# A change to a kernel

A Trainium2 kernel in raw Bass. Each change is traced through the code before it is run; then its result is given, and at the end why.

## The inputs

The reference program's inputs, by name, type and shape:

~~~text
x: float32 [16, 256, 512]
ctx_2048: float32 [16, 256, 512]
L0_attn_ln_gamma: float32 [512]
L0_attn_ln_beta: float32 [512]
L0_attn_W_in: float32 [1536, 512]
L0_attn_b_in: float32 [1536]
L0_attn_short_w: float32 [1536, 3]
L0_attn_short_b: float32 [1536]
L0_attn_k: float32 [512, 1024]
L0_attn_conv_bias: float32 [512]
L0_attn_W_out: float32 [512, 512]
L0_attn_b_out: float32 [512]
L0_xattn_ssm_kernel: float32 [32, 512]
L0_xattn_D: float32 [32]
L0_ffn_w1: float32 [2048, 512]
L0_ffn_w2: float32 [512, 2048]
~~~

## The kernel

This version passes the check below. Parts that the changes do not touch are left out, as marked.

~~~python
from contextlib import ExitStack
import concourse.bass as bass
from concourse import mybir
ALU = mybir.AluOpType
ACT = mybir.ActivationFunctionType
AX_X = mybir.AxisListType.X
F32 = mybir.dt.float32
F16 = mybir.dt.float16
BF16 = mybir.dt.bfloat16
U32 = mybir.dt.uint32
P = 128
T, B, D = 16, 256, 512
DC = D // P
E = 3 * D
EC = E // P
F = 2048
FC = F // P
# ... lines 18 to 20 left out
GROUPS = D // G8
HALF = B // P
QUAD = 4
NQ = T // QUAD
H, HD, L = 32, 8, 512
LB = L // P
PAIRS = 36
TOEP = P + L
EPS = 1e-5
# ... lines 30 to 35 stand in the diff
def hyena_block(nc, w, early, dram):
    NSLOT = 2 * 3 * DC
    KINDS = EC // DC
    KIND_AT = (1, 2, 0)
    X1, V, X0 = range(3)
    PARTS = 4
    with ExitStack() as ctx:
        def sb(name, shape, dt=F32):
            return ctx.enter_context(nc.sbuf_tensor(name, shape, dt))
        def ps(name, shape, dt=F32):
            return ctx.enter_context(nc.psum_tensor(name, shape, dt))
        def sem(name):
            return ctx.enter_context(nc.semaphore(name))
        x_quad = sb("x_quad", [P, 2, QUAD, D])
        stats = sb("stats", [P, HALF * NQ, QUAD, 6])
        meanvar = sb("meanvar", [P, HALF * NQ, QUAD, 2])
        rstd = sb("rstd", [P, HALF * NQ, QUAD])
        x_hi, x_lo = w["x_hi"], w["x_lo"]
# ... lines 54 to 57 left out
        v_ct = sb("v_ct", [P, T, P])
# ... lines 59 to 74 left out
        wout_raw = view(v_tok[:, :], 0, (D, DC), (1, D))
        vectors = view(w["block_diag"][:, :, :], T * (DC - 1) * P, (D, 4), (1, D))
        gamma_bc, beta_bc = vectors[:, 0, :], vectors[:, 1, :]
        product = [vectors[:, 2, :], vectors[:, 3, :]]
        ssm_pad = view(conv_all[0:H, :, :, :], 2 * T * P, (1, TOEP))
        k_raw = view(conv_all[:, :, :, :], 2 * T * P + TOEP, (WRAP, DC), (1, WRAP))
        k_circle = view(conv_all[:, :, :, :], 2 * T * P + TOEP + DC * WRAP, (WRAP, DC), (1, WRAP))
# ... lines 82 to 88 stand in the diff
        x_loaded = [sem(f"x_loaded{i}") for i in range(HALF * NQ)]
        x_stats = sem("x_stats")
        x_agg = sem("x_agg")
# ... lines 92 to 186 left out
        with nc.Block() as block:
            @block.sync
            def _(sp):
# ... lines 190 to 270 left out
                for hf in range(HALF):
# ... lines 272 to 282 left out
                    for t in range(T):
                        R = hf * T + t
# ... lines 285 to 288 left out
            def _(pe):
                def free_bank(Q, dc):
                    hf, q = divmod(Q, NQ)
                    done = hf * DC
# ... lines 293 to 300 left out
                def turn_quad(Q):
                    for dc in range(DC):
# ... lines 303 to 309 left out
                        for t in range(QUAD):
                            last = nc.tensor.transpose(x_bank(n)[:, t, :],
                                                       quad_buf(Q)[:, t, dc * P:(dc + 1) * P], w["ident"][:, :])
                        last.then_inc(x_turned, 1)
                def slot(hf, s):
# ... lines 315 to 323 left out
                    for j, (wt, xt) in enumerate(((w["w_hi"], x_hi), (w["w_hi"], x_lo), (w["w_lo"], x_hi))):
                        for dc in range(DC):
                            for q in range(2):
# ... lines 327 to 330 left out
                                last = nc.tensor.matmul(slot_bank[n % 2][:, q, :], wt[:, dc, e * P:(e + 1) * P], xt[:, dc, cols],
                                                        start=(j == 0 and dc == 0), stop=(j == 2 and dc == DC - 1))
                    last.then_inc(slot_full, 1)
                def chain_piece(hf, cc, piece, others=(), quad=None):
                    first = chain_counts(hf, cc, piece)
                    for k in range(4):
# ... lines 337 to 355 left out
                        for i in range(4):
                            j = 4 * (T1_ORDER[k] if piece == 0 else k) + i
                            out = turn_bank[n % 4][:, i, :]
                            if piece == 0:
                                last = nc.tensor.transpose(out, conv[V][:, T - 1 - j, :], w["ident"][:, :])
                            elif piece == 1:
                                last = nc.tensor.transpose(out, v_tok[:, j * P:(j + 1) * P], w["ident"][:, :])
                            elif piece == 2:
                                last = nc.tensor.matmul(out, v_ct[:, j, :], w["block_diag"][:, T * cc + j, :], start=True, stop=True)
                            else:
                                last = nc.tensor.transpose(out, view(v_tok[:, :], j, (T, P)), w["ident"][:, :])
                        last.then_inc(ch_full, 1)
                def out_step(R):
# ... lines 369 to 377 left out
                    for cc in range(DC):
                        last = nc.tensor.matmul(slot_bank[R // 2 % 2][:, R % 2, :], y[:, cc, t, :], w["wout_t"][:, cc, :],
                                                start=(cc == 0), stop=(cc == DC - 1))
                    last.then_inc(out_full, 1)
                def turn_w_in(cc):
                    for k in range(KINDS):
# ... lines 384 to 389 left out
                        for dc in range(DC):
                            last = nc.tensor.transpose(w_bank(e)[:, dc, :], raw_w_in(e)[:, dc * P:(dc + 1) * P], w["ident"][:, :])
                        last.then_inc(w_turned, 1)
                def turn_w_out():
                    pe.wait_ge(wout_loaded, 16)
                    for j in range(DC):
                        pe.wait_ge(*turn_read(KINDS + DC * NQ + j - 4))
                        for dc in range(DC):
                            last = nc.tensor.transpose(wout_bank(j)[:, dc, :], wout_raw[:, j, dc * P:(dc + 1) * P], w["ident"][:, :])
                        last.then_inc(wout_turned, 1)
                def sum_matrix(m):
# ... lines 401 to 404 left out
                    nc.tensor.matmul(turn_bank[0][:, 0, m:m + 1], ones[:, :], total[:, m:m + 1], start=True, stop=True).then_inc(summed, 1)
                def turn_part(i):
                    pe.wait_ge(ternary, i + 1)
                    for hh in range(2):
                        if i >= 2:
# ... lines 410 to 416 stand in the diff
                        last.then_inc(part_turned, 1)
                pe.wait_ge(ident_made, 2)
                turn_w_in(0)
# ... lines 420 to 461 left out
                for lb in range(L // P):
                    last = nc.tensor.transpose(turn_bank[0][:, lb, :], early["ctx_rev"][:, 0, lb * P:(lb + 1) * P], w["ident"][:, :])
                last.then_inc(early["ctx_turned"], 1)
            @block.scalar
            def _(act):
                def split_hi(Q):
                    q = Q % NQ
                    for dc in range(DC):
                        n = DC * Q + dc
                        act.wait_ge(x_turned, n + 1)
                        nc.scalar.copy(x_hi[:, dc, q * 512:(q + 1) * 512], x_bank(n)[:, :, :].rearrange("p t b -> p (t b)")).then_inc(x_hi_done, 1)
                def slot(hf, s):
# ... lines 474 to 487 left out
                    nc.scalar.activation(u[:, TAPS - 1 + t0:TAPS - 1 + t0 + T // 2, :].rearrange("p t b -> p (t b)"), src, ACT.Identity,
                                         scale=w["unscale"][:, e:e + 1], bias=w["bias"][:, e:e + 1]).then_inc(u_done, 1)
# ... lines 490 to 496 left out
                    nc.scalar.activation(conv[kind][:, t0:t0 + T // 2, :].rearrange("p t b -> p (t b)"), src, ACT.Identity,
                                         scale=w["tap_scale"][:, e:e + 1], bias=w["tap_bias"][:, e:e + 1]).then_inc(tap2_done, 1)
                def chain_piece(hf, cc, piece):
# ... lines 500 to 502 left out
                    for k in range(4):
                        n = first + k
                        act.wait_ge(ch_full, n + 1)
                        bank = turn_bank[n % 4]
                        if piece == 0:
                            out = view(v_tok[:, :], 4 * T1_ORDER[k], (T, P), (1, 4))
                            nc.scalar.copy(out, bank[:, :, :].rearrange("p t c -> p c t")).then_inc(ch_copied, 1)
                        elif piece == 1:
                            nc.scalar.copy(v_ct[:, 4 * k:4 * k + 4, :], bank[:, :, :]).then_inc(ch_copied, 1)
                        else:
                            nc.scalar.copy(v_tok[:, k * 512:(k + 1) * 512], bank[:, :, :].rearrange("p g c -> p (g c)")).then_inc(ch_copied, 1)
                def scale_w_in(i):
                    act.wait_ge(unscales, i + 1)
                    for e in range(i * KINDS, (i + 1) * KINDS):
                        nc.scalar.activation(raw_w_in(e), raw_w_in(e), ACT.Copy, scale=row_inv[:, e:e + 1]).then_inc(win_scaled, 1)
                def copy_w_in(i):
                    for e in range(i * KINDS, (i + 1) * KINDS):
                        act.wait_ge(w_turned, e + 1)
                        nc.scalar.copy(w["w_hi"][:, :, e * P:(e + 1) * P], w_bank(e)[:, :, :]).then_inc(w_hi_done, 1)
                def copy_w_out():
                    for j in range(DC):
                        act.wait_ge(wout_turned, j + 1)
                        nc.scalar.copy(w["wout_t"][:, :, j * P:(j + 1) * P], wout_bank(j)[:, :, :]).then_inc(wout_done, 1)
# ... lines 526 to 532 left out
                def make_ternary(i):
                    act.wait_ge(rounded, i + 1)
                    if i >= 2:
                        act.wait_ge(part_turned, 2 * (i - 1))
                    nc.scalar.activation(part_q[i % 2], part_raw[i], ACT.Identity, bias=w["minus_round"][:, 0:1]).then_inc(ternary, 1)
# ... lines 538 to 544 stand in the diff
                            out = view(w["w2_t"], hh * (FC // 2) * D + (i - PARTS) * P, (D, FC // 2), (1, P))
                        src = view(bank, 0, (DC * P, 2), (P, DC), (1, P)) if i < PARTS else view(bank, 0, (P, FC // 2), (1, P))
                        nc.scalar.copy(out, src).then_inc(part_done, 1)
                scale_w_in(0)
# ... lines 549 to 585 left out
                copy_twice(nc, early["kx"], turn_bank[0][:, :, :].rearrange("p a b -> p (a b)")).then_inc(early["kx_done"], 1)
            @block.vector
            def _(dve):
                def norm_quad_stats(Q):
# ... lines 590 to 592 left out
                    for t in range(QUAD):
                        dve.wait_ge(x_stats, QUAD * Q + t + 1)
                        nc.vector.bn_aggr(meanvar[:, Q, t, :], stats[:, Q, t, :]).then_inc(x_agg, 1)
                def norm_quad(Q):
                    dve.wait_ge(x_rstd, Q + 1)
                    for t in range(QUAD):
                        x = quad_buf(Q)[:, t, :]
                        last = nc.vector.tensor_scalar(x, x, meanvar[:, Q, t, 0:1], rstd[:, Q, t:t + 1], ALU.subtract, ALU.mult)
                    last.then_inc(x_normed, 1)
                def split_lo(Q):
                    q = Q % NQ
                    for dc in range(DC):
# ... lines 605 to 607 left out
                        nc.vector.tensor_tensor(x_lo[:, dc, cols], x_bank(n)[:, :, :].rearrange("p t b -> p (t b)"), x_hi[:, dc, cols], ALU.subtract).then_inc(x_lo_done, 1)
                def slot(hf, s):
# ... lines 610 to 622 left out
                    if kind == V:
                        dve.wait_ge(conv_done, n + 1)
                        other = conv[X1][:, t0:t0 + T // 2, :].rearrange("p t b -> p (t b)")
                        nc.vector.tensor_tensor(acc, acc, other, ALU.mult).then_inc(vx_done, 1)
# ... lines 627 to 661 left out
                def measure_w_in(i):
                    part = slice(i * KINDS, (i + 1) * KINDS)
                    for e in range(i * KINDS, (i + 1) * KINDS):
                        dve.wait_ge(times_gamma, e + 1)
                        last = nc.vector.tensor_reduce(row_max[:, e:e + 1], raw_w_in(e), AX_X, ALU.max, apply_absolute_value=True)
# ... lines 667 to 674 left out
                    link(nc.vector.tensor_tensor(w["bias"][:, part], w["bias"][:, part], b_in_col[:, part], ALU.add))
# ... lines 676 to 722 left out
                for hf in range(HALF):
# ... lines 724 to 750 left out
                    for t in range(T):
                        R = hf * T + t
# ... lines 753 to 771 left out
            def _(pool):
# ... lines 773 to 776 left out
                    nc.gpsimd.tensor_tensor(rstd[:, Q, :], rstd[:, Q, :], w["neg_half"][:, 0:QUAD], ALU.pow).then_inc(x_rstd, 1)
# ... lines 778 to 784 left out
                    nc.gpsimd.tensor_tensor(r_rstd[:, i:i + 1], r_rstd[:, i:i + 1], w["neg_half"][:, 0:1], ALU.pow).then_inc(res_rstd, 1)
# ... lines 786 to 789 left out
                nc.gpsimd.memset(w["ident"][:, :], 0.0).then_inc(ident_made, 1)
# ... lines 791 to 793 left out
                nc.gpsimd.memset(w["neg_half"][:, :], -0.5).then_inc(consts_made, 1)
                nc.gpsimd.memset(ones[:, :], 1.0).then_inc(consts_made, 1)
                nc.gpsimd.memset(w["minus_round"][:, :], -ROUND).then_inc(consts_made, 1)
# ... lines 797 to 799 left out
                nc.gpsimd.tensor_copy(w["ident16"][:, :], w["ident"][:, :]).then_inc(ident_made, 1)
# ... lines 801 to 809 left out
                for hf in range(HALF):
# ... lines 811 to 815 left out
                    for t in range(T):
# ... lines 817 to 819 left out
                        if not more and t in RMS_AT:
                            m = RMS_AT[t]
                            pool.wait_ge(mean_made, m + 1)
                            nc.gpsimd.tensor_tensor(rms[:, m:m + 1], rms[:, m:m + 1], w["neg_half"][:, 0:1], ALU.pow).then_inc(rms_made, 1)
# ... lines 824 to 826 left out
        self.buf = c % 2
    def back(self, d):
        return Head(self.c - d, self.r)
    def exists(self):
        return self.r is not None or 0 <= self.c < H
    def count(self, per, j):
        v = per * self.c + j
        assert v >= 0
        return v if self.r is None else self.r * (UNROLL * per) + v
# ... lines 836 to 843 left out
def reverse_blocks(nc, early, buf):
    ctx, rev = (early[name][:, buf, :].rearrange("p (n l) -> p n l", l=P) for name in ("ctx_tok", "ctx_rev"))
    return nc.scalar.copy(rev, ctx[:, :, ::-1])
def copy_twice(nc, out, bank):
    return nc.scalar.copy(out.rearrange("p n (r i) -> p n r i", r=2), view(bank, 0, (HD, LB * T), (0, 2), (1, HD)))
def pair_products(nc, kx, kv):
    W2 = 2 * HD
    nc.vector.tensor_tensor(view(kv, 0, (PAIRS, LB * T), (HD, 4), (1, HD)), view(kx, 0, (W2, LB * T), (0, 4), (1, HD)),
                            view(kx, 0, (W2, LB * T), (1, 4), (1, HD)), ALU.mult)
    return nc.vector.tensor_tensor(view(kv, 4 * HD, (PAIRS, LB * T), (1, 4)), view(kx, 0, (W2, LB * T), (1, 4)),
                                   view(kx, 4, (W2, LB * T), (1, 4)), ALU.mult)
def heads_block(nc, w, early, dram):
    ROW64 = 64
    PLANE = 12
    with ExitStack() as ctx:
        def sb(name, shape, dt=F32):
            return ctx.enter_context(nc.sbuf_tensor(name, shape, dt))
        def ps(name, shape, dt=F32):
            return ctx.enter_context(nc.psum_tensor(name, shape, dt))
        def sem(name):
            return ctx.enter_context(nc.semaphore(name))
# ... lines 865 to 873 left out
        up1 = sb("up1", [P, T, PLANE])
        dn2 = sb("dn2", [P, T, 2 * HD])
        dn1 = sb("dn1", [P, T, HD])
        att = sb("att", [P, 2, LB, T * HD])
        x2 = sb("x2", [P, 2, D])
        eps_col = sb("eps_col", [P, 1])
# ... lines 880 to 892 stand in the diff
        h_step = sb("h_step", [P, 1])
# ... lines 894 to 905 stand in the diff
        hq_bank = ps("hq_bank", [P, 512])
        ff_bank = ps("ff_bank", [P, 512])
        ctx_loaded, toep_loaded = early["ctx_loaded"], early["toep_loaded"]
# ... lines 909 to 916 left out
        eps_made = sem("eps_made")
# ... lines 918 to 922 left out
        dn1_more = sem("dn1_more")
        att_done = sem("att_done")
        att_back = sem("att_back")
# ... lines 926 to 931 stand in the diff
        ff1_full = sem("ff1_full")
        g_done = sem("g_done")
        g_maxed = sem("g_maxed")
        hq_steps = sem("hq_steps")
        hq_rounded = sem("hq_rounded")
        hq_turned = sem("hq_turned")
        hq_t_done = sem("hq_t_done")
        ff2_full = sem("ff2_full")
# ... lines 940 to 945 stand in the diff
            return dram[name][:, bass.ds(first, HD), :] if head.r is not None else dram[name][:, first:first + HD, :]
        def steps(engine, body):
            FIRST = 4
# ... lines 949 to 956 left out
        with nc.Block() as block:
            @block.sync
            def _(sp):
                def load(name, tile, head, loaded):
                    src = rows(name, head, sp)
                    return lambda: sp.dma_start(tile[:, head.buf, :], src).then_inc(loaded[head.buf], 16)
# ... lines 963 to 971 left out
                def load_toep(head):
                    src = toeplitz(dram, head.index(sp))
                    sp.wait_ge(conv_full, head.back(2).count(4, 4))
                    sp.dma_start(toep[:, head.buf, :], src).then_inc(toep_loaded[head.buf], 16)
                def load_residual(head):
                    start = load("x1_scratch", x1_res, head, x1r_loaded)
                    if head.c >= 2:
                        sp.wait_ge(a_steps, head.back(2).count(3, 1))
                    start()
                def store(head):
                    dst = rows("out", head, sp)
                    sp.wait_ge(o_done, head.count(1, 1))
                    sp.dma_start(dst, o[:, head.buf, :]).then_inc(stored[head.buf], 16)
# ... lines 985 to 1003 left out
            def _(pe):
                def turn_ctx(head):
                    pe.wait_ge(ctx_reversed, head.count(1, 1))
                    pe.wait_ge(kx_done, head.back(1).count(1, 1))
                    if head.c >= 3:
                        pe.wait_ge(xq_t_done, head.back(3).count(1, 1))
                    for lb in range(LB):
                        last = nc.tensor.transpose(ctx_bank[:, lb * P:(lb + 1) * P], ctx_rev[:, head.buf, lb * P:(lb + 1) * P], w["ident"][:, :])
                    last.then_inc(ctx_turned, 1)
                def turn_x1(head):
                    pe.wait_ge(x1_loaded[head.buf], head.loads())
                    if head.c >= 2:
                        pe.wait_ge(a_steps, head.back(2).count(3, 1))
                    for lb in range(LB):
                        last = nc.tensor.transpose(back_bank[:, lb * P:(lb + 1) * P], x1_tok[:, head.buf, lb * P:(lb + 1) * P], w["ident"][:, :])
                    last.then_inc(x1_turned, 1)
                def convolve(head, tb, blocks):
                    if blocks[0] == 0:
                        if tb == 0:
                            pe.wait_ge(toep_loaded[head.buf], head.loads())
# ... lines 1024 to 1028 left out
                    for sb_ in blocks:
                        for hh in range(2):
                            last = nc.tensor.matmul(view(conv_bank[tb % 2][:, hh, :], 0, (ROW64, T // 2), (1, PAIRS)),
                                                    toep[:, head.buf, (tb - sb_) * P:(tb - sb_ + 1) * P],
                                                    kv[head.buf][:, sb_ * T + hh * T // 2:sb_ * T + (hh + 1) * T // 2, :],
                                                    start=(sb_ == 0), stop=(sb_ == tb))
                    if blocks[-1] == tb:
                        last.then_inc(conv_full, 1)
                def turn_back(head):
# ... lines 1038 to 1042 left out
                    for lb in range(LB):
                        last = nc.tensor.transpose(back_bank[:, lb * P:(lb + 1) * P], att[:, head.buf, lb, :], w["ident"][:, :])
                    last.then_inc(att_back, 1)
                def turn_hq(head, late=False):
                    for k, bank in enumerate((hq_bank, ff_bank)):
                        pe.wait_ge(hq_rounded, head.count(2, k + 1))
                        if k == 0 and head.c >= 1:
# ... lines 1050 to 1059 stand in the diff
                        if fc % (FC // 2) == 0:
                            pe.wait_ge(hq_t_done, head.count(2, 1 + 2 * fc // FC))
# ... lines 1062 to 1073 stand in the diff
                    for k in range(4):
                        bank = (ff_bank, back_bank)[k % 2]
                        if k >= 2:
                            pe.wait_ge(g_done, head.count(4, k - 1))
                        elif k == 1 and head.back(-2).exists():
                            pe.wait_ge(qx_done, head.back(-2).count(1, 1))
                        elif k == 1:
                            pe.wait_ge(a_steps, head.count(3, 1))
                        elif k == 0 and head.c >= 1:
                            pe.wait_ge(hq_t_done, head.back(2 if late else 1).count(2, 2))
                        for dc in range(DC):
                            last = nc.tensor.matmul(bank[:, :], xq_t[:, dc, :], w["w1_t"][:, dc, k * 512:(k + 1) * 512],
                                                    start=(dc == 0), stop=(dc == DC - 1))
                        last.then_inc(ff1_full, 1)
                def body(n):
# ... lines 1089 to 1097 left out
                    late = n.r is None and n.c == H
                    if late:
                        turn_xq(n.back(1))
                        ffn1(n.back(1), late)
                    if n.back(2).exists():
                        turn_hq(n.back(2), late)
# ... lines 1104 to 1110 left out
                    if n.back(1).exists() and not late:
# ... lines 1112 to 1114 left out
                    if n.back(1).exists() and not late:
# ... lines 1116 to 1118 left out
            def _(act):
                def reverse_ctx(head):
                    act.wait_ge(ctx_loaded[head.buf], head.loads())
                    if head.c >= 2:
                        act.wait_ge(ctx_turned, head.back(2).count(1, 1))
                    reverse_blocks(nc, early, head.buf).then_inc(ctx_reversed, 1)
                def copy_ctx(head):
                    act.wait_ge(ctx_turned, head.count(1, 1))
                    act.wait_ge(kv_done, head.back(1).count(1, 1))
                    copy_twice(nc, kx, ctx_bank[:, :]).then_inc(kx_done, 1)
                def copy_x1(head):
                    act.wait_ge(x1_turned, head.count(1, 1))
                    if head.c >= 2:
# ... lines 1132 to 1157 stand in the diff
                                             scale=x_unscale[:, head.buf:head.buf + 1]).then_inc(g_done, 1)
                copy_x1(Head(0))
                def body(n):
                    late = n.r is None and n.c == H
                    if n.back(2).exists():
                        round_hq(n.back(2))
                        if not late:
                            copy_hq(n.back(2))
                    if n.back(-1).exists():
                        copy_ctx(n.back(-1))
                        copy_x1(n.back(-1))
# ... lines 1169 to 1178 stand in the diff
                def products(head):
                    dve.wait_ge(kx_done, head.count(1, 1))
                    if head.c >= 2:
                        dve.wait_ge(conv_full, head.back(2).count(4, 4))
                    pair_products(nc, kx, kv[head.buf]).then_inc(kv_done, 1)
                def times_q_up(head, tb):
# ... lines 1185 to 1195 left out
                    q = qx[:, head.buf, tb * T:(tb + 1) * T, :]
                    W2 = 2 * HD
                    nc.vector.tensor_tensor(view(z_up[:, b, :, :], 0, (4 * PLANE, T), (PLANE + 1, 4), (1, HD)),
                                            view(conv, 0, (ROW64, T), (HD, 4), (1, HD)),
                                            view(q, 0, (W2, T), (0, 4), (1, HD)), ALU.mult)
                def times_q_dn(head, tb):
                    b = tb % 2
                    conv = conv_bank[b][:, :, :]
                    q = qx[:, head.buf, tb * T:(tb + 1) * T, :]
                    W2 = 2 * HD
                    nc.vector.tensor_tensor(z_dn[:, b, :, 0:3, :],
                                            view(conv, HD, (ROW64, T), (HD, 3), (1, HD)),
                                            view(q, 1, (W2, T), (1, 3), (1, HD)), ALU.mult)
                    nc.vector.tensor_tensor(view(z_dn[:, b, :, :, :], 3 * HD, (4 * HD, T), (4, 2), (1, 4)),
                                            view(conv, 4 * HD, (ROW64, T), (0, 2), (1, 4)),
                                            view(q, 4, (W2, T), (4, 2), (1, 4)), ALU.mult).then_inc(z_done, 1)
                def times_q(head, tb):
                    times_q_up(head, tb)
                    times_q_dn(head, tb)
                def attend(head):
                    dve.wait_ge(att_back, head.count(1, 1))
                    dve.wait_ge(x1r_loaded[head.buf], head.loads())
                    if head.c >= 2:
                        dve.wait_ge(o_steps, head.back(2).count(3, 1))
                    nc.vector.tensor_tensor(x2[:, head.buf, :], back_bank[:, :], x1_res[:, head.buf, :], ALU.add).then_inc(a_steps, 1)
# ... lines 1221 to 1260 stand in the diff
                        dve.wait_ge(g_done, head.count(4, k + 1))
                        nc.vector.tensor_reduce(g_max[:, k:k + 1], g[:, k * 512:(k + 1) * 512], AX_X, ALU.max,
# ... lines 1263 to 1269 stand in the diff
                    nc.vector.scalar_tensor_tensor(out=out, in0=hq_bank[:, :], scalar=h_unscale[:, head.buf:head.buf + 1], in1=x2[:, head.buf, :],
                                                   op0=ALU.mult, op1=ALU.add).then_inc(o_steps, 1)
# ... lines 1272 to 1282 stand in the diff
                        times_q(n, 0)
                    if late:
                        attend(n.back(1))
                        dve.wait_ge(a_steps, n.back(1).count(3, 2))
# ... lines 1287 to 1293 stand in the diff
                        attend(n.back(1))
                        dve.wait_ge(a_steps, n.back(1).count(3, 2))
                    if n.exists():
                        times_q_up(n, 2)
                    if n.back(1).exists() and not late:
# ... lines 1299 to 1312 stand in the diff
                    if n.exists():
                        times_q_up(n, 3)
                    if n.back(2).exists():
# ... lines 1316 to 1323 stand in the diff
            @block.gpsimd
            def _(pool):
                def add_up(head, tb):
                    b = tb % 2
                    up, dn = z_up[:, b, :, :], z_dn[:, b, :, :, :].rearrange("p t m j -> p t (m j)")
                    W = 2 * PLANE
                    pool.wait_ge(z_done, head.count(4, tb + 1))
                    nc.gpsimd.tensor_tensor(up2[:, :, :], up[:, :, 0:W], up[:, :, W:2 * W], ALU.add).then_inc(up2_done, 1)
                    nc.gpsimd.tensor_tensor(dn2[:, :, :], dn[:, :, 0:2 * HD], dn[:, :, 2 * HD:4 * HD], ALU.add).then_inc(dn2_done, 1)
                    pool.wait_ge(up2_done, head.count(4, tb + 1))
                    nc.gpsimd.tensor_tensor(up1[:, :, :], up2[:, :, 0:PLANE], up2[:, :, PLANE:W], ALU.add).then_inc(up1_done, 1)
                    pool.wait_ge(dn2_done, head.count(4, tb + 1))
                    nc.gpsimd.tensor_tensor(dn1[:, :, :], dn2[:, :, 0:HD], dn2[:, :, HD:2 * HD], ALU.add).then_inc(dn1_done, 1)
                    pool.wait_ge(up1_done, head.count(4, tb + 1))
                    pool.wait_ge(dn1_done, head.count(4, tb + 1))
                    nc.gpsimd.tensor_tensor(dn1[:, :, 0:3], dn1[:, :, 0:3], up1[:, :, HD:HD + 3], ALU.add).then_inc(dn1_more, 1)
                    pool.wait_ge(dn1_more, head.count(4, tb + 1))
                    if tb == 0 and head.c >= 2:
# ... lines 1342 to 1354 stand in the diff
                pool.wait_ge(eps_made, 1)
# ... lines 1356 to 1368 stand in the diff
def build(nc, dram):
    with ExitStack() as ctx:
# ... lines 1371 to 1383 stand in the diff
            ("toep", ((L, 2), (1, L))),
            ("kx", ((2 * HD, LB * T), (1, 2 * HD))),
            ("kv", ((PAIRS, LB * T), (1, PAIRS))),
        ))}
        for name in ("ctx_reversed", "ctx_turned", "kx_done", "kv_done"):
            early[name] = ctx.enter_context(nc.semaphore(name))
        for name in ("ctx_loaded", "toep_loaded"):
            early[name] = [ctx.enter_context(nc.semaphore(f"{name}{i}")) for i in range(2)]
        early["res"] = sb("res", [P, 4, D])
        early["res_stored"] = [ctx.enter_context(nc.semaphore(f"res_stored{i}")) for i in range(4)]
        with ExitStack() as first:
            def sb_first(name, shape, dt=F32):
                return first.enter_context(nc.sbuf_tensor(name, shape, dt))
            w.update({
                "w_hi": sb_first("w_hi", [P, DC, E], F16), "w_lo": sb_first("w_lo", [P, DC, E], F16),
                "wout_t": sb_first("wout_t", [P, DC, D]),
                "taps": sb_first("taps", [P, EC, TAPS]), "bias": sb_first("bias", [P, EC]), "unscale": sb_first("unscale", [P, EC]),
# ... lines 1401 to 1410 left out
def kernel(**inputs):
# ... lines 1412 to 1421 left out
    dram["out"] = nc.dram_tensor("out_0", (T, B, D), F32, kind="ExternalOutput").ap()
# ... lines 1423 to 1428 left out
~~~

## The check

Each version is built for the chip and then run in the instruction-level simulator with its race detector on. The run must end, and the outputs must be finite and agree with the reference within bounds. A version can fail by a data race, a semaphore race, a deadlock, NaN or inf, wrong values, a read of memory that it has not written, or a refusal by the build. The simulator fills memory that was never written with NaN and refuses most reads of bytes that still belong to an earlier tile.

## Change 1, to the kernel above

~~~diff
--- before.py
+++ after.py
@@ -30,6 +30,8 @@
 ROUND = 12582912.0
 QMAX = 127.0
 TINY = 1e-30
+HALF_ONE = 1536.0
+LOW_HALF = 12582912.0 + 0x6600
 def view(ap, offset, *dims):
     return bass.AP(ap.tensor, ap.offset + offset, [ap.ap[0], *[list(d) for d in dims]])
 UNROLL = 4
@@ -82,7 +84,7 @@
         part_raw = [view(x_quad[:, :, :, :], 0, (1, F)), view(x_quad[:, :, :, :], F, (1, F)),
                     *[view(w[name][:, :, :].bitcast(F32), 0, (1, F)) for name in ("w_hi", "w_lo")], view(u[:, :, :], 0, (1, F)),
                     *[view(conv_all[:, :, :, :], n * F, (1, F)) for n in range(3)]]
-        part_q = [view(v_ct[:, :, :].bitcast(BF16), n * F, (1, F)) for n in range(2)]
+        part_q = [view(v_ct[:, :, :].bitcast(F16), n * F, (1, F)) for n in range(2)]
         squares = v_tok[:, :]
         slot_bank = [ps(f"slot_bank{i}", [P, 2, 512]) for i in range(2)]
         turn_bank = [ps(f"turn_bank{i}", [P, 4, P]) for i in range(4)]
@@ -410,7 +412,7 @@
                             pe.wait_ge(part_done, 2 * (i - 2) + hh + 1)
                         if i == 0 and hh == 0:
                             pe.wait_ge(mean_made, 2)
-                        out = turn_bank[2 * (i % 2) + hh][:, :, :].rearrange("p a b -> p (a b)").bitcast(BF16)
+                        out = turn_bank[2 * (i % 2) + hh][:, :, :].rearrange("p a b -> p (a b)").bitcast(F16)
                         for j in range(FC // 2):
                             src = part_q[i % 2][:, (hh * FC // 2 + j) * P:(hh * FC // 2 + j + 1) * P]
                             last = nc.tensor.transpose(out[:, j * P:(j + 1) * P], src, w["ident16"][:, :])
@@ -538,7 +540,7 @@
                 def copy_part(i):
                     for hh in range(2):
                         act.wait_ge(part_turned, 2 * i + hh + 1)
-                        bank = turn_bank[2 * (i % 2) + hh][:, :, :].rearrange("p a b -> p (a b)").bitcast(BF16)
+                        bank = turn_bank[2 * (i % 2) + hh][:, :, :].rearrange("p a b -> p (a b)").bitcast(F16)
                         if i < PARTS:
                             out = view(w["w1_t"], (4 * i + 2 * hh) * P, (P, 2), (F, DC), (1, P))
                         else:
@@ -880,13 +882,13 @@
         a_stats = sb("a_stats", [P, 6])
         a_mv = sb("a_mv", [P, 2])
         a_rstd = sb("a_rstd", [P, 1])
+        a_shift = sb("a_shift", [P, 1])
         x_amax = sb("x_amax", [P, 1])
         x_step = sb("x_step", [P, 1])
         x_scale = sb("x_scale", [P, 1])
         x_unscale = sb("x_unscale", [P, 2])
         xq_f = sb("xq_f", [P, D])
-        xq = sb("xq", [P, 2, D], BF16)
-        xq_t = sb("xq_t", [P, DC, P], BF16)
+        xq_t = sb("xq_t", [P, DC, P], F16)
         g = sb("g", [P, F])
         g_max = sb("g_max", [P, 4 + 1])
         h_amax = sb("h_amax", [P, 1])
@@ -894,12 +896,14 @@
         h_scale = sb("h_scale", [P, 1])
         h_unscale = sb("h_unscale", [P, 2])
         hq_f = sb("hq_f", [P, F])
-        hq = sb("hq", [P, F], BF16)
-        hq_t = sb("hq_t", [P, FC, P], BF16)
+        hq_t = sb("hq_t", [P, FC, P], F16)
         o = sb("o", [P, 2, D])
         o_stats = sb("o_stats", [P, 6])
         o_mv = sb("o_mv", [P, 2])
         o_rstd = sb("o_rstd", [P, 1])
+        o_shift = sb("o_shift", [P, 1])
+        xq_low = view(xq_f[:, :].bitcast(F16), 0, (2, D))
+        hq_low = view(hq_f[:, :].bitcast(F16), 0, (2, F))
         conv_bank = [ps(f"conv_bank{i}", [P, 2, 512]) for i in range(2)]
         back_bank = ps("back_bank", [P, 512])
         ctx_bank = ps("ctx_bank", [P, 512])
@@ -926,6 +930,9 @@
         a_steps = sem("a_steps")
         a_rstd0 = sem("a_rstd0")
         a_rstd1 = sem("a_rstd1")
+        a_shifted = sem("a_shifted")
+        x2_normed = sem("x2_normed")
+        xq_done = sem("xq_done")
         xq_steps = sem("xq_steps")
         xq_turned = sem("xq_turned")
         xq_t_done = sem("xq_t_done")
@@ -940,6 +947,7 @@
         o_steps = sem("o_steps")
         o_rstd0 = sem("o_rstd0")
         o_rstd1 = sem("o_rstd1")
+        o_shifted = sem("o_shifted")
         o_done = sem("o_done")
         def rows(name, head, engine):
             first = head.index(engine) * HD
@@ -1050,10 +1058,10 @@
                             pe.wait_ge(o_steps, head.back(1).count(3, 1))
                         if k == 1 and late:
                             pe.wait_ge(g_done, head.back(-1).count(4, 3))
-                        out = bank[:, :].bitcast(BF16)
+                        out = bank[:, :].bitcast(F16)
                         for i in range(FC // 2):
                             fc = k * FC // 2 + i
-                            last = nc.tensor.transpose(out[:, i * P:(i + 1) * P], hq[:, fc * P:(fc + 1) * P], w["ident16"][:, :])
+                            last = nc.tensor.transpose(out[:, i * P:(i + 1) * P], hq_low[:, fc * P:(fc + 1) * P], w["ident16"][:, :])
                         last.then_inc(hq_turned, 1)
                 def ffn2(head):
                     for fc in range(FC):
@@ -1062,12 +1070,12 @@
                         last = nc.tensor.matmul(hq_bank[:, :], hq_t[:, fc, :], w["w2_t"][:, fc, :], start=(fc == 0), stop=(fc == FC - 1))
                     last.then_inc(ff2_full, 1)
                 def turn_xq(head):
-                    pe.wait_ge(xq_steps, head.count(7, 7))
+                    pe.wait_ge(xq_done, head.count(1, 1))
                     if head.back(-2).exists():
                         pe.wait_ge(kx_done, head.back(-2).count(1, 1))
-                    out = ctx_bank[:, :].bitcast(BF16)
+                    out = ctx_bank[:, :].bitcast(F16)
                     for dc in range(DC):
-                        last = nc.tensor.transpose(out[:, dc * P:(dc + 1) * P], xq[:, head.buf, dc * P:(dc + 1) * P], w["ident16"][:, :])
+                        last = nc.tensor.transpose(out[:, dc * P:(dc + 1) * P], xq_low[:, dc * P:(dc + 1) * P], w["ident16"][:, :])
                     last.then_inc(xq_turned, 1)
                 def ffn1(head, late=False):
                     pe.wait_ge(xq_t_done, head.count(1, 1))
@@ -1132,26 +1140,41 @@
                         act.wait_ge(z_done, head.back(2).count(4, 4))
                     copy_twice(nc, qx[:, head.buf, :, :], back_bank[:, :]).then_inc(qx_done, 1)
                 def round_hq(head):
+                    act.wait_ge(hq_steps, head.count(4, 3))
                     for k in range(2):
                         half = slice(k * F // 2, (k + 1) * F // 2)
-                        act.wait_ge(hq_steps, head.count(6, 4 + k))
                         if head.c >= 1:
                             act.wait_ge(hq_turned, head.back(1).count(2, k + 1))
-                        nc.scalar.activation(hq[:, half], hq_f[:, half], ACT.Identity, bias=w["minus_round"][:, 0:1]).then_inc(hq_rounded, 1)
+                        nc.scalar.activation(hq_f[:, half], g[:, half], ACT.Copy, scale=h_scale[:, 0:1], bias=LOW_HALF).then_inc(hq_rounded, 1)
                 def copy_hq(head):
                     if head.c >= 1:
                         act.wait_ge(ff2_full, head.back(1).count(1, 1))
                     for k, bank in enumerate((hq_bank, ff_bank)):
                         act.wait_ge(hq_turned, head.count(2, k + 1))
-                        nc.scalar.copy(hq_t[:, k * FC // 2:(k + 1) * FC // 2, :].rearrange("p f n -> p (f n)"), bank[:, :].bitcast(BF16)).then_inc(hq_t_done, 1)
+                        nc.scalar.activation(hq_t[:, k * FC // 2:(k + 1) * FC // 2, :].rearrange("p f n -> p (f n)"), bank[:, :].bitcast(F16),
+                                             ACT.Copy, bias=-HALF_ONE).then_inc(hq_t_done, 1)
+                def norm_x2(head):
+                    act.wait_ge(a_shifted, head.count(1, 1))
+                    nc.scalar.activation(x2[:, head.buf, :], x2[:, head.buf, :], ACT.Identity,
+                                         scale=a_rstd[:, 0:1], bias=a_shift[:, 0:1]).then_inc(x2_normed, 1)
+                def round_xq(head):
+                    act.wait_ge(xq_steps, head.count(4, 3))
+                    if head.c >= 1:
+                        act.wait_ge(xq_turned, head.back(1).count(1, 1))
+                    nc.scalar.activation(xq_f[:, :], x2[:, head.buf, :], ACT.Copy, scale=x_scale[:, 0:1], bias=LOW_HALF).then_inc(xq_done, 1)
+                def norm_out(head):
+                    out = o[:, head.buf, :]
+                    act.wait_ge(o_shifted, head.count(1, 1))
+                    nc.scalar.activation(out, out, ACT.Identity, scale=o_rstd[:, 0:1], bias=o_shift[:, 0:1]).then_inc(o_done, 1)
                 def copy_xq(head):
                     act.wait_ge(xq_turned, head.count(1, 1))
                     if head.c >= 1:
                         act.wait_ge(ff1_full, head.back(1).count(4, 4))
-                    nc.scalar.copy(xq_t[:, :, :].rearrange("p c n -> p (c n)"), ctx_bank[:, :].bitcast(BF16)[:, 0:D]).then_inc(xq_t_done, 1)
+                    nc.scalar.activation(xq_t[:, :, :].rearrange("p c n -> p (c n)"), ctx_bank[:, :].bitcast(F16)[:, 0:D],
+                                         ACT.Copy, bias=-HALF_ONE).then_inc(xq_t_done, 1)
                 def gelu(head):
                     if head.c >= 1:
-                        act.wait_ge(hq_steps, head.back(1).count(6, 5))
+                        act.wait_ge(hq_rounded, head.back(1).count(2, 2))
                     for k in range(4):
                         act.wait_ge(ff1_full, head.count(4, k + 1))
                         nc.scalar.activation(g[:, k * 512:(k + 1) * 512], (ff_bank, back_bank)[k % 2][:, :], ACT.Gelu,
@@ -1169,10 +1192,16 @@
                     if n.back(-2).exists():
                         reverse_ctx(n.back(-2))
                     if n.back(1).exists():
+                        norm_x2(n.back(1))
+                        round_xq(n.back(1))
                         copy_xq(n.back(1))
+                    if n.back(2).exists() and not late:
+                        norm_out(n.back(2))
+                    if n.back(1).exists():
                         gelu(n.back(1))
                     if late:
                         copy_hq(n.back(2))
+                        norm_out(n.back(2))
                 steps(act, body)
             @block.vector
             def _(dve):
@@ -1221,40 +1250,32 @@
                     dve.wait_ge(a_steps, head.count(3, 1))
                     nc.vector.bn_stats(a_stats[:, :], x2[:, head.buf, :]).then_inc(a_steps, 1)
                 def mean_of_att(head):
+                    if head.c >= 1:
+                        dve.wait_ge(a_shifted, head.back(1).count(1, 1))
                     nc.vector.bn_aggr(a_mv[:, :], a_stats[:, :]).then_inc(a_steps, 1)
-                def quantise_x2(head):
-                    x = x2[:, head.buf, :]
+                def measure_x2(head):
                     def step(j, ins):
                         ins.then_inc(xq_steps, 1)
-                        dve.wait_ge(xq_steps, head.count(7, j))
-                    dve.wait_ge(a_rstd1, head.count(1, 1))
-                    step(1, nc.vector.tensor_scalar(x, x, a_mv[:, 0:1], a_rstd[:, 0:1], ALU.subtract, ALU.mult))
-                    step(2, nc.vector.tensor_reduce(x_amax[:, :], x, AX_X, ALU.max, apply_absolute_value=True))
-                    step(3, nc.vector.tensor_scalar(x_step[:, :], x_amax[:, :], EPS, 1.0 / QMAX, ALU.max, ALU.mult))
-                    step(4, nc.vector.reciprocal(x_scale[:, :], x_step[:, :]))
-                    nc.vector.tensor_scalar(xq_f[:, :], x, x_scale[:, 0:1], ROUND, ALU.mult, ALU.add).then_inc(xq_steps, 1)
+                        dve.wait_ge(xq_steps, head.count(4, j))
+                    dve.wait_ge(x2_normed, head.count(1, 1))
+                    step(1, nc.vector.tensor_reduce(x_amax[:, :], x2[:, head.buf, :], AX_X, ALU.max, apply_absolute_value=True))
+                    step(2, nc.vector.tensor_scalar(x_step[:, :], x_amax[:, :], EPS, 1.0 / QMAX, ALU.max, ALU.mult))
+                    if head.c >= 1:
+                        dve.wait_ge(xq_done, head.back(1).count(1, 1))
+                    nc.vector.reciprocal(x_scale[:, :], x_step[:, :]).then_inc(xq_steps, 1)
                     if head.c >= 2:
                         dve.wait_ge(g_done, head.back(2).count(4, 4))
                     nc.vector.tensor_scalar(x_unscale[:, head.buf:head.buf + 1], x_step[:, :], w["inv_rms"][:, 0:1], None, ALU.mult).then_inc(xq_steps, 1)
-                    dve.wait_ge(xq_steps, head.count(7, 5))
-                    if head.c >= 2:
-                        dve.wait_ge(xq_turned, head.back(2).count(1, 1))
-                    nc.vector.tensor_scalar(xq[:, head.buf, :], xq_f[:, :], -ROUND, None, ALU.add).then_inc(xq_steps, 1)
                 def scale_of_g(head):
                     def step(j, ins):
                         ins.then_inc(hq_steps, 1)
-                        dve.wait_ge(hq_steps, head.count(6, j))
+                        dve.wait_ge(hq_steps, head.count(4, j))
                     dve.wait_ge(g_maxed, head.count(4, 4))
                     step(1, nc.vector.tensor_reduce(h_amax[:, :], g_max[:, :], AX_X, ALU.max))
                     step(2, nc.vector.tensor_scalar(h_step[:, :], h_amax[:, :], 1.0 / QMAX, None, ALU.mult))
+                    if head.c >= 1:
+                        dve.wait_ge(hq_rounded, head.back(1).count(2, 2))
                     nc.vector.reciprocal(h_scale[:, :], h_step[:, :]).then_inc(hq_steps, 1)
-                def scale_g(head):
-                    dve.wait_ge(hq_steps, head.count(6, 3))
-                    for k in range(2):
-                        half = slice(k * F // 2, (k + 1) * F // 2)
-                        if head.c >= 1:
-                            dve.wait_ge(hq_rounded, head.back(1).count(2, k + 1))
-                        nc.vector.tensor_scalar(hq_f[:, half], g[:, half], h_scale[:, 0:1], ROUND, ALU.mult, ALU.add).then_inc(hq_steps, 1)
                     nc.vector.tensor_scalar(h_unscale[:, head.buf:head.buf + 1], h_step[:, :], w["inv_rms"][:, 1:2], None, ALU.mult).then_inc(hq_steps, 1)
                 def maxima_of_g(head):
                     for k in range(4):
@@ -1263,7 +1284,7 @@
                                                 apply_absolute_value=True).then_inc(g_maxed, 1)
                 def finish(head):
                     dve.wait_ge(ff2_full, head.count(1, 1))
-                    dve.wait_ge(hq_steps, head.count(6, 6))
+                    dve.wait_ge(hq_steps, head.count(4, 4))
                     if head.c >= 2:
                         dve.wait_ge(stored[head.buf], head.back(2).loads())
                     out = o[:, head.buf, :]
@@ -1272,11 +1293,9 @@
                     dve.wait_ge(o_steps, head.count(3, 1))
                     nc.vector.bn_stats(o_stats[:, :], out).then_inc(o_steps, 1)
                 def mean_of_out(head):
+                    if head.c >= 1:
+                        dve.wait_ge(o_shifted, head.back(1).count(1, 1))
                     nc.vector.bn_aggr(o_mv[:, :], o_stats[:, :]).then_inc(o_steps, 1)
-                def norm_out(head):
-                    out = o[:, head.buf, :]
-                    dve.wait_ge(o_rstd1, head.count(1, 1))
-                    nc.vector.tensor_scalar(out, out, o_mv[:, 0:1], o_rstd[:, 0:1], ALU.subtract, ALU.mult).then_inc(o_done, 1)
                 def body(n):
                     late = n.r is None and n.c == H
                     if n.exists():
@@ -1287,7 +1306,6 @@
                         mean_of_att(n.back(1))
                     if n.back(2).exists() and not (n.r is None and n.c == H + 1):
                         scale_of_g(n.back(2))
-                        scale_g(n.back(2))
                     if n.exists():
                         times_q(n, 1)
                     if n.back(1).exists() and not late:
@@ -1299,14 +1317,13 @@
                         mean_of_att(n.back(1))
                     if n.exists():
                         times_q_dn(n, 2)
-                    if n.back(1).exists():
-                        quantise_x2(n.back(1))
                     if n.back(-1).exists():
                         products(n.back(-1))
+                    if n.back(1).exists():
+                        measure_x2(n.back(1))
                     if late:
                         maxima_of_g(n.back(1))
                         scale_of_g(n.back(1))
-                        scale_g(n.back(1))
                     if n.back(2).exists():
                         finish(n.back(2))
                         dve.wait_ge(o_steps, n.back(2).count(3, 2))
@@ -1316,8 +1333,6 @@
                         mean_of_out(n.back(2))
                     if n.exists():
                         times_q_dn(n, 3)
-                    if n.back(2).exists():
-                        norm_out(n.back(2))
                     if n.back(1).exists() and not late:
                         maxima_of_g(n.back(1))
                 steps(dve, body)
@@ -1342,13 +1357,24 @@
                         pool.wait_ge(att_back, head.back(2).count(1, 1))
                     nc.gpsimd.tensor_tensor(att[:, head.buf, tb, :].rearrange("p (t j) -> p t j", j=HD), dn1[:, :, :], up1[:, :, 0:HD],
                                             ALU.add).then_inc(att_done, 1)
-                def rstd(head, steps_, mv, out, half, done, used, per, j):
-                    pool.wait_ge(steps_, head.count(3, 3))
+                def rstd_of_att(head):
+                    pool.wait_ge(a_steps, head.count(3, 3))
                     if head.c >= 1:
-                        pool.wait_ge(used, head.back(1).count(per, j))
-                    nc.gpsimd.tensor_tensor(out[:, :], mv[:, 1:2], eps_col[:, :], ALU.add).then_inc(half, 1)
-                    pool.wait_ge(half, head.count(1, 1))
-                    nc.gpsimd.tensor_tensor(out[:, :], out[:, :], w["neg_half"][:, 0:1], ALU.pow).then_inc(done, 1)
+                        pool.wait_ge(x2_normed, head.back(1).count(1, 1))
+                    nc.gpsimd.tensor_tensor(a_rstd[:, :], a_mv[:, 1:2], eps_col[:, :], ALU.add).then_inc(a_rstd0, 1)
+                    pool.wait_ge(a_rstd0, head.count(1, 1))
+                    nc.gpsimd.tensor_tensor(a_rstd[:, :], a_rstd[:, :], w["neg_half"][:, 0:1], ALU.pow).then_inc(a_rstd1, 1)
+                    pool.wait_ge(a_rstd1, head.count(1, 1))
+                    nc.gpsimd.tensor_scalar(a_shift[:, :], a_mv[:, 0:1], a_rstd[:, 0:1], -1.0, ALU.mult, ALU.mult).then_inc(a_shifted, 1)
+                def rstd_of_out(head):
+                    pool.wait_ge(o_steps, head.count(3, 3))
+                    if head.c >= 1:
+                        pool.wait_ge(o_done, head.back(1).count(1, 1))
+                    nc.gpsimd.tensor_tensor(o_rstd[:, :], o_mv[:, 1:2], eps_col[:, :], ALU.add).then_inc(o_rstd0, 1)
+                    pool.wait_ge(o_rstd0, head.count(1, 1))
+                    nc.gpsimd.tensor_tensor(o_rstd[:, :], o_rstd[:, :], w["neg_half"][:, 0:1], ALU.pow).then_inc(o_rstd1, 1)
+                    pool.wait_ge(o_rstd1, head.count(1, 1))
+                    nc.gpsimd.tensor_scalar(o_shift[:, :], o_mv[:, 0:1], o_rstd[:, 0:1], -1.0, ALU.mult, ALU.mult).then_inc(o_shifted, 1)
                 nc.gpsimd.memset(z_up[:, :, :, :], 0.0).then_inc(z_zeroed, 1)
                 nc.gpsimd.memset(g_max[:, 4:5], EPS).then_inc(z_zeroed, 1)
                 nc.gpsimd.memset(eps_col[:, :], EPS).then_inc(eps_made, 1)
@@ -1356,13 +1382,13 @@
                 def body(n):
                     if n.exists():
                         add_up(n, 0)
+                        add_up(n, 1)
                     if n.back(1).exists():
-                        rstd(n.back(1), a_steps, a_mv, a_rstd, a_rstd0, a_rstd1, xq_steps, 7, 1)
+                        rstd_of_att(n.back(1))
                     if n.exists():
-                        add_up(n, 1)
                         add_up(n, 2)
                     if n.back(2).exists():
-                        rstd(n.back(2), o_steps, o_mv, o_rstd, o_rstd0, o_rstd1, o_done, 1, 1)
+                        rstd_of_out(n.back(2))
                     if n.exists():
                         add_up(n, 3)
                 steps(pool, body)
@@ -1371,13 +1397,13 @@
         def sb(name, shape, dt=F32):
             return ctx.enter_context(nc.sbuf_tensor(name, shape, dt))
         w = {
-            "ident": sb("ident", [P, P]), "ident16": sb("ident16", [P, P], BF16), "neg_half": sb("neg_half", [P, QUAD]),
+            "ident": sb("ident", [P, P]), "ident16": sb("ident16", [P, P], F16), "neg_half": sb("neg_half", [P, QUAD]),
             "inv_rms": sb("inv_rms", [P, 2]), "minus_round": sb("minus_round", [P, 1]),
             "block_diag": sb("block_diag", [P, GROUPS, P]),
             "x_hi": sb("x_hi", [P, DC, T * P], F16), "x_lo": sb("x_lo", [P, DC, T * P], F16),
         }
-        w["w1_t"] = w["x_hi"][:, :, :].bitcast(BF16)
-        w["w2_t"] = w["x_lo"][:, :, :].bitcast(BF16).rearrange("p c (k e) -> p (c k) e", e=D)
+        w["w1_t"] = w["x_hi"][:, :, :]
+        w["w2_t"] = w["x_lo"][:, :, :].rearrange("p c (k e) -> p (c k) e", e=D)
         early = {name: view(w["block_diag"][:, :, :], n * 2 * L, *dims) for n, (name, dims) in enumerate((
             ("ctx_tok", ((L, 2), (1, L))),
             ("ctx_rev", ((L, 2), (1, L))),
~~~

### Trace

**Step 1. The hunks in order.**
- Constants `HALF_ONE = 1536.0` and `LOW_HALF` are added.
- `part_q`, the `turn_part` and `copy_part` bitcasts, `ident16`, `w1_t` and `w2_t` go from BF16 to F16.
- `xq` and `hq` are removed. `xq_low` and `hq_low` are F16 views, step 2, of `xq_f` and `hq_f`. `xq_t` and `hq_t` become F16. `a_shift` and `o_shift` are new.
- Semaphores `a_shifted`, `x2_normed`, `xq_done` and `o_shifted` are added.
- PE: `turn_hq` and `turn_xq` read the low halves, and `turn_xq` waits on `xq_done`.
- ACT: `round_hq` scales `g` itself; `norm_x2`, `round_xq` and `norm_out` are new; `copy_hq` and `copy_xq` subtract 1536; `gelu` waits on `hq_rounded`.
- DVE: `quantise_x2` becomes `measure_x2` (4 counts instead of 7), placed after `products`. `scale_g` and `norm_out` leave, and `hq_steps` goes from 6 to 4 per head.
- Pool: `rstd` splits in two, each with a shift, and `rstd_of_att` moves behind `add_up(n, 1)`.

**Step 2. Is the bit trick exact?** 12582912.0 is 0x4B400000, one unit per integer step. Adding 0x6600 + q gives 0x4B406600 + q, with q from -127 to 127. The low half 0x6600 is fp16 1024·1.5 = 1536, where one step is 1, so the half reads 1536 + q. `view(..., 0, (2, D))` takes the even, low halves. The transpose writes contiguous even counts (512 or 1024 two-byte slots), the form in which the Trainium skill's PSUM page says each element lands at its own address. ACT reads fp16 from PSUM, which that page allows, and writes SBUF. The result q is exact in F16. Values are sound.

**Step 3. Weights.** Ternary values are exact in F16; `x_hi` and `x_lo` are already F16 of the same bytes. Both matmul operands are now F16. `ACT.Copy` with a pointer scale occurs in `scale_w_in`; the constant bias is an immediate, and the ScalarE page allows immediates or pointers for both. Pool's `tensor_scalar` touches only SBUF `[P, 1]`, within its own partitions.

**Step 4. `hq_f`, `g`, `h_scale`.** `round_hq(h)` waits `hq_steps` 4h+3 (the reciprocal), and per half `hq_turned` of h-1, so PE has finished with `hq_f`. `gelu(h)` overwrites `g` after `hq_rounded` of h-1 at 2, which implies `hq_steps` 3 and hence `g_maxed` 4. `h_scale` is rewritten only after `hq_rounded` of h-1. `h_unscale` is the fourth increment, and `finish` waits `count(4, 4)`. All ordered.

**Step 5. `x2`, `a_shift`, `o`.** `norm_x2` waits `a_shifted`, which follows `a_steps` 3, hence `bn_stats` and `bn_aggr`. `mean_of_att` waits `a_shifted` of h-1 before rewriting `a_mv`; Pool waits `x2_normed` of h-1 before rewriting `a_rstd` and `a_shift`. `attend(h)` overwrites the buffer of h-2: `measure_x2(h-1)` has already waited `xq_done` of h-2, so ACT's read is finished. On the out side, `o_done` of h-1 guards `o_rstd` and `o_shift`, `o_shifted` guards `o_mv`, and `stored` guards `o`. `xq_f` is guarded by `xq_turned` of h-1. Closed.

**Step 6. Deadlock in a middle trip n?** ACT runs `norm_x2(n-1)`, which needs Pool after `add_up(n, 1)`, which needs `times_q(n, 1)`; DVE issues that before `attend(n-1)`. `products(n+1)` needs `kx_done` from `copy_ctx(n+1)`, before `norm_x2` on ACT. `norm_out(n-2)` before `gelu(n-1)` needs `mean_of_out`, behind `times_q_up(n, 3)`. That needs PE's last convolution to precede `ffn1`; the lines (1112 to 1118) are left out, so it cannot be fully closed. Their count fits an `ffn1` that stands last in the body.

**Step 7. Deadlock in the late body, n = H?** ACT: `round_hq(H-2)`, `norm_x2(H-1)`, `round_xq`, `copy_xq`, `gelu(H-1)`, `copy_hq(H-2)`, `norm_out(H-2)`. DVE: `measure_x2(H-1)`, `maxima_of_g(H-1)`, `scale_of_g(H-1)`, `finish(H-2)`. PE: `turn_xq(H-1)`, `ffn1(H-1)`, `turn_hq(H-2)`. Each wait is met in turn. Body H+1 runs `norm_out(H-1)`, since `late` is false there. No cycle.

**Step 8. Who orders `x_unscale`?** The removed wait in `turn_xq` was `xq_steps, head.count(7, 7)`, above the sixth increment, the write of `x_unscale`. That wait carried the write to ACT through `xq_turned`. Now the increments are 1 reduce, 2 `x_step`, 3 reciprocal, 4 `x_unscale`. `round_xq` waits `act.wait_ge(xq_steps, head.count(4, 3))`, one short of the write. `turn_xq` waits `xq_done`, which carries only count 3. `gelu` reads `scale=x_unscale[:, head.buf:head.buf + 1]` after `hq_rounded` of h-1 and `ff1_full`. No printed line waits for count 4.

**Step 9. Does a later DVE increment cover it?** VectorE is a strict FIFO, and this code takes a later increment as covering earlier instructions (`last.then_inc` in `norm_quad`). In a middle trip `norm_out(n-2)` stands before `gelu(n-1)` and waits `o_shifted`, which needs `o_steps` 3 from `mean_of_out`, issued after `measure_x2(n-1)`. Middle heads are therefore covered.

**Step 10. The ends.** At n = 1, head 0, `n.back(2)` does not exist, so there is no `norm_out` before `gelu(0)`; its chain is `xq_steps` 3, `xq_done` 1, `xq_turned` 1, `xq_t_done` 1, `ff1_full` 1. An unseen PE wait might still help here. At n = H, `norm_out(H-2)` stands after `gelu(H-1)`. DVE's next instruction after the `x_unscale` write is the first reduction of `maxima_of_g(H-1)`, behind `dve.wait_ge(g_done, head.count(4, k + 1))`, which `gelu(H-1)` itself must raise. So no later DVE increment can reach `gelu(H-1)` before its k = 0 read. PE's printed waits in `ffn1(H-1)` are `xq_t_done`, `hq_t_done` of H-3, `a_steps` and `g_done`, none of which follows the write. The write of `x_unscale` for head H-1 and ACT's read are unordered.

**Step 11. Does timing hide it?** The write follows the reciprocal by one tiny instruction, while ACT still has a 512-element rounding, four transposes, a copy and a matmul group ahead. The values would very likely be right. The check runs a race detector, though, and an access pair without a semaphore path is what it looks for.

**Step 12. Weighing.** Values, types and buffer reuse close, and the late body has no cycle. The unseen PE order in step 6 is a lesser risk. The fault met on every schedule is the missing path from the fourth `xq_steps` increment to `gelu`, certain at head H-1 and apparent at head 0. The forecast is a data race on `x_unscale` in SBUF.

Verdict before the run: it fails with a data race (chance of passing: 14 in 100).

### Result

The version failed with a data race.

~~~text
RaceCondition: Single-core race (core 0)
READ(x_unscale) without proper synchronization with prior op WRITE(x_unscale) which is DVE instruction #529, but this READ is only synchronized with DVE instructions through #528.
Prior Instruction I-6826 : DVE TensorScalarPtr out=[dt.float32@x_unscale_set:[[2, 128], [1, 1]]] in=[dt.float32@x_step_set:[[1, 128], [1, 1]], dt.float32@inv_rms_set:[[2, 128], [1, 1]]] op0=AluOpType.mult reverse0=False op1=AluOpType.bypass reverse1=False apply_transpose=False is_tensor_scalar_addr=False is_scalar_tensor_tensor=False is_tensor_tensor_scan=False negate_second_output=False  update:S[xq_steps]++1
Current Instruction I-6264 : ACT Activation wait:S[ff1_full]>=1 out=[dt.float32@g_set:[[2048, 128], [1, 512]]] in=[dt.float32@ff_bank_set:[[512, 128], [1, 512]], 0, dt.float32@x_unscale_set:[[2, 128], [1, 1]], 0] func=ActivationFunctionType.Gelu  update:S[g_done]++1
~~~

## Trying a fix

Steps 8 and 10 found it. DVE #529 writes `x_unscale` with the fourth `xq_steps` increment; ACT's Gelu at `ff1_full>=1`, head 0, is synchronized only through #528, the reciprocal. `round_xq` must wait for count 4; it precedes every `gelu` on ACT and needs no added wait.

~~~diff
--- before.py
+++ after.py
@@ -1159,5 +1159,5 @@
                                          scale=a_rstd[:, 0:1], bias=a_shift[:, 0:1]).then_inc(x2_normed, 1)
                 def round_xq(head):
-                    act.wait_ge(xq_steps, head.count(4, 3))
+                    act.wait_ge(xq_steps, head.count(4, 4))
                     if head.c >= 1:
                         act.wait_ge(xq_turned, head.back(1).count(1, 1))
~~~

ACT now observes the write before `round_xq`, and hence before `gelu` of the same head, at both ends and in the middle. The write itself waits only for `g_done` of two heads earlier, which ACT has already issued, so no cycle arises. What remains is what the race hid: the left-out PE order around `ffn1` against `norm_out`, or a value or race fault in a later head. These are likely sound, so a pass is expected. Chance of passing: 80 in 100.

The patched version passed the check.

The run confirms that count 4 in `round_xq` closes the race and that no deadlock follows in the simulator; the patched version was not run on a chip. The patch cures the fault. It orders slightly more than the read needs, since `round_xq` does not read `x_unscale`; by the code, a wait for count 4 in `gelu` would order the read as well. "waits only for `g_done`" holds for what lies between the third and fourth increments; the earlier waits of `measure_x2` also precede the write.

## Why change 1 failed

A read on another engine needs a semaphore path from the write's own increment, or from a later compute instruction or drain of the writing engine. The message shows the rule, and the Trainium skill's architecture page agrees that engines synchronise only through semaphores. Before the change, `xq_steps, head.count(7, 7)` in `turn_xq` lay above the write's sixth increment and protected the read. Whether a chip would read a stale value at head 0 is not shown: nothing orders the read there, and the failing version was not run on a chip.

The trace in hindsight. The forecast was right. Step 8 decided it: it recounted the four increments, found the wait "one short of the write", and saw that the old count 7 lay above the sixth.

Step 2 miscounts: each transpose writes `P` = 128 two-byte slots, and 512 or 1024 is what the transposes of one bank fill together. 128 is even and contiguous too, so its conclusion stands.

Step 9's cover for middle heads holds by the code: `norm_out(n-2)` waits `o_shifted`, behind `mean_of_out`, behind `measure_x2(n-1)`.

Step 10 left head 0 open to "an unseen PE wait"; the message settles that none helps. Its finding at head H-1 follows from the printed lines, but the failing run stopped at head 0 and never showed it. Step 6 rested on left-out PE lines and on the guess that "Their count fits". The patched version leaves the PE order as it was and passed, so the simulator met no deadlock there. Step 11's claim about values is a guess that no run of the failing version shows.

To carry over. When a change lowers the count that a consumer chain waits for, list every write whose increment the old count covered, and find for each reader on another engine a wait that still carries the write to it, at the first and last trips too, where conditional blocks drop out.
